# A change to a kernel

A Trainium2 kernel in raw Bass. Each change is traced through the code before it is run; then its result is given, and at the end why.

## The inputs

From the reference program:

~~~python
kernel_name = 'mk_perceiver_d4_seqx_r4_7e44f1'
~~~

The reference program's inputs, by name, type and shape:

~~~text
x: float32 [4, 256, 256]
ctx_1024: float32 [4, 4096, 256]
L0_xattn_Wq: float32 [256, 256]
L0_xattn_Wk: float32 [256, 256]
L0_xattn_Wv: float32 [256, 256]
L0_xattn_Wo: float32 [256, 256]
L0_xattn_q_norm_w: float32 [16]
L0_xattn_k_norm_w: float32 [16]
L0_attn_time_maa_x: float32 [256]
L0_attn_time_maa_w: float32 [256]
L0_attn_time_maa_k: float32 [256]
L0_attn_time_maa_v: float32 [256]
L0_attn_time_maa_r: float32 [256]
L0_attn_time_maa_g: float32 [256]
L0_attn_time_maa_w1: float32 [256, 160]
L0_attn_time_maa_w2: float32 [5, 32, 256]
L0_attn_time_decay: float32 [256]
L0_attn_time_decay_w1: float32 [256, 64]
L0_attn_time_decay_w2: float32 [64, 256]
L0_attn_time_faaaa: float32 [16, 16]
L0_attn_W_r: float32 [256, 256]
L0_attn_W_k: float32 [256, 256]
L0_attn_W_v: float32 [256, 256]
L0_attn_W_g: float32 [256, 256]
L0_attn_W_o: float32 [256, 256]
L0_attn_ln_gamma: float32 [256]
L0_attn_ln_beta: float32 [256]
L0_ffn_gate_w: float32 [64, 256]
L0_ffn_w_gate: float32 [64, 192, 256]
L0_ffn_w_up: float32 [64, 192, 256]
L0_ffn_w_down: float32 [64, 256, 192]
L1_xattn_Wq: float32 [256, 256]
L1_xattn_Wkv: float32 [256, 512]
L1_xattn_Wo: float32 [256, 256]
L1_xattn_rel_bias: float32 [32, 16]
L1_attn_r1_w: float32 [256, 128]
L1_attn_r1_b: float32 [128]
L1_attn_ln_g: float32 [128]
L1_attn_ln_b: float32 [128]
L1_attn_r2_w: float32 [128, 6]
L1_attn_r2_b: float32 [6]
L1_attn_temp: float32 [1]
L1_attn_route_bias: float32 [6]
L1_attn_W1: float32 [6, 256, 384]
L1_attn_b1: float32 [6, 384]
L1_attn_W2: float32 [6, 384, 256]
L1_attn_b2: float32 [6, 256]
L1_ffn_Wg: float32 [16, 256]
L1_ffn_W1: float32 [16, 256, 256]
L1_ffn_b1: float32 [16, 256]
L1_ffn_W2: float32 [16, 256, 256]
L1_ffn_b2: float32 [16, 256]
L1_ffn_W3: float32 [16, 256, 256]
L1_ffn_b3: float32 [16, 256]
L2_xattn_Wq: float32 [256, 256]
L2_xattn_Wk: float32 [256, 256]
L2_xattn_Wv: float32 [256, 256]
L2_xattn_Wo: float32 [256, 256]
L2_attn_W_in: float32 [3072, 256]
L2_attn_b_in: float32 [3072]
L2_attn_W_out: float32 [256, 1024]
L2_attn_b_out: float32 [256]
L2_ffn_ln_g: float32 [256]
L2_ffn_ln_b: float32 [256]
L2_ffn_wq: float32 [256, 256]
L2_ffn_wk: float32 [256, 256]
L2_ffn_wv: float32 [256, 256]
L2_ffn_wo: float32 [256, 256]
L2_ffn_gate_w: float32 [8, 256]
L2_ffn_w1: float32 [8, 256, 1024]
L2_ffn_b1: float32 [8, 1024]
L2_ffn_w2: float32 [8, 1024, 256]
L2_ffn_b2: float32 [8, 256]
L3_xattn_Wq: float32 [256, 256]
L3_xattn_bq: float32 [256]
L3_xattn_Wk: float32 [256, 256]
L3_xattn_bk: float32 [256]
L3_xattn_Wv: float32 [256, 256]
L3_xattn_bv: float32 [256]
L3_xattn_Wp: float32 [256, 256]
L3_xattn_bp: float32 [256]
L3_attn_W_u: float32 [256, 256]
L3_attn_b_u: float32 [256]
L3_attn_W_g: float32 [256, 256]
L3_attn_b_g: float32 [256]
L3_attn_A: float32 [256, 256]
L3_attn_Bm: float32 [256, 256]
L3_attn_Cm: float32 [256, 256]
L3_attn_D: float32 [256]
L3_ffn_W1: float32 [1024, 256]
L3_ffn_b1: float32 [1024]
L3_ffn_W2: float32 [256, 1024]
L3_ffn_b2: float32 [256]
L3_ffn_scale: float32 []
~~~

## The kernel

This version passes the check below. Parts that the changes do not touch are left out, as marked.

~~~python
from contextlib import ExitStack, contextmanager
import math
import concourse.bass as bass
from concourse import mybir
F32 = mybir.dt.float32
BF16 = mybir.dt.bfloat16
ALU = mybir.AluOpType
ACT = mybir.ActivationFunctionType
AX = mybir.AxisListType
P = 128
B, T, C = 4, 256, 256
N = B * T
TT = N // P
CT = C // P
S = 4096
KT = S // P
KC = 512
BANK = 512
H, D = 16, 16
HT = P // D
class Core:
    def __init__(self, nc, ctx, dram):
        self.nc, self.ctx, self.dram = nc, ctx, dram
        sb = lambda name, shape, dt=F32: ctx.enter_context(nc.sbuf_tensor(name, shape, dt))
        self.x = sb("x_tok", [P, TT, C])
        self.xn = sb("xn_tok", [P, TT, C])
        self.xnT = sb("xn_feat", [P, CT, N])
        self.ident = sb("ident", [P, P])
        self.ones = sb("ones", [P, P])
        self.identb = sb("identb", [P, P], BF16)
        self.fold = sb("fold", [P, 32])
# ... lines 32 to 37 stand in the diff
            return ctx.enter_context(self.nc.sbuf_tensor(f"t{self.count}", shape, dt))
        return tensor
@contextmanager
def phase(core, *names):
    nc = core.nc
    core.count += 1
    sems = [nc.alloc_semaphore(f"p{core.count}_{n}") for n in names]
# ... lines 45 to 48 left out
def chain(engine, sem):
    count = [0]
    def link(instruction):
        count[0] += 1
        instruction.then_inc(sem, 1)
        engine.wait_ge(sem, count[0])
    return link
def load(core, pairs):
    with phase(core, "landed") as (block, landed):
        @block.sync
        def _(sp):
            for dst, src in pairs:
                sp.dma_start(dst, src).then_inc(landed, 16)
            sp.wait_ge(landed, 16 * len(pairs))
def ktiles(ap):
    return ap.rearrange("(k p) n -> p k n", p=P)
def layer_norm(core, src, dst, dstT, loads=(), eps=1e-5, gain=None, shift=None, bias=None,
               constants=()):
    nc, ps = core.nc, core.ps
    with ExitStack() as c:
        sb = core.allocator(c)
        stats, mv, rstd = sb([P, TT, 6]), sb([P, TT, 2]), sb([P, TT])
        with phase(core, "landed", "stats_done", "agg", "var_ready", "root_done", "rstd_done", "norm_done",
# ... lines 72 to 74 left out
            def _(sp):
                for d, s in loads:
                    sp.dma_start(d, s).then_inc(landed, 16)
                if loads:
                    sp.wait_ge(landed, 16 * len(loads))
# ... lines 80 to 96 left out
                def _(pool):
                    link = chain(pool, set_done)
                    for d, value in constants:
                        link(nc.gpsimd.memset(d, value))
            if bias is not None:
                @block.gpsimd
                def _(pool):
                    pool.wait_ge(landed, 16 * len(loads))
                    for t in range(TT):
                        pool.wait_ge(norm_done, t + 1)
                        nc.gpsimd.tensor_tensor(src[:, t, :], src[:, t, :], bias, ALU.add)
            @block.tensor
            def _(pe):
                for t in range(TT):
                    pe.wait_ge(norm_done, t + 1)
                    for k in range(CT):
                        nc.tensor.transpose(ps[:, CT * (t // 4) + k, (t % 4) * P:(t % 4 + 1) * P],
                                            dst[:, t, k * P:(k + 1) * P], core.ident[:, :]).then_inc(turned, 1)
# ... lines 115 to 129 left out
def linear_features(core, w, x, kt, mt, finish, engine="scalar", cols=N):
    nc, ps = core.nc, core.ps
# ... lines 132 to 150 left out
def linear_tokens(core, x, w, kt, m, finish, engine="vector", tiles=TT):
    nc, ps = core.nc, core.ps
# ... lines 153 to 170 left out
def add_to_residual(core):
    return lambda t, product: core.nc.vector.tensor_tensor(core.x[:, t, :], product, core.x[:, t, :], ALU.add)
def setup(core):
    nc, d = core.nc, core.dram
    load(core, [(core.ident[:, :], d["c_ident"]), (core.block16[:, :], d["c_block16"]),
                (core.fold[:, :], d["c_fold"]),
                (core.x[:, :, :], d["x"].rearrange("b (t p) c -> p (b t) c", p=P))])
    with phase(core) as (block,):
# ... lines 179 to 184 stand in the diff
    with phase(core, "stored") as (block, stored):
        @block.sync
        def _(sp):
            sp.dma_start(out.rearrange("b (t p) c -> p (b t) c", p=P), core.x[:, :, :]).then_inc(stored, 16)
            sp.wait_ge(stored, 16)
def l3_ffn(core):
    nc, d, ps = core.nc, core.dram, core.ps
    HID = 1024
    MT = HID // P
    with ExitStack() as c:
        sb = core.allocator(c)
# ... lines 196 to 210 left out
        layer_norm(core, core.x, core.xn, core.xnT, loads=[
            (w1[:, :, :], ktiles(d["L3_ffn_W1"])), (w2[:, :, :], ktiles(d["L3_ffn_W2"])),
            (b1[:, :], d["L3_ffn_b1"]), (b2[:, :], d["L3_ffn_b2"]),
            (scale[:, :], d["L3_ffn_scale"]),
            (rowmask[:, :, 0], d["c_eye4"]), (blockmask[:, :], d["c_block4"])], bias=b2[:, :])
        tok = lambda b, first: xnd[b, first:first + 8, :].rearrange("(i two) c -> i two c", two=2)[:, 0, :]
        with phase(core, "out_tok", "in_tok", "w") as (block, out_tok, in_tok, w):
            @block.sync
            def _(sp):
                sp.dma_start(xnd.rearrange("b (t p) c -> p (b t) c", p=P), core.xn[:, :, :]).then_inc(out_tok, 16)
# ... lines 221 to 245 left out
            def _(pe):
                for b in range(B):
                    for k in range(CT):
                        mm = nc.tensor.matmul(ps[0:4, b, 0:T], od1[:, b, k, :], core.xnT[:, k, b * T:(b + 1) * T],
                                              start=k == 0, stop=k == CT - 1)
                mm.then_inc(ready, 1)
            @block.scalar
            def _(act):
                act.wait_ge(ready, 1)
                nc.scalar.copy(p1[:, :].rearrange("p (b t) -> p b t", b=B), ps[0:4, 0:4, 0:T])
# ... lines 256 to 269 left out
            def _(act):
                for i, (m, b) in enumerate(tiles):
                    act.wait_ge(product_ready, i + 1)
                    nc.scalar.activation(h[:, m, b * T:(b + 1) * T], ps[:, i % 8, 0:T], ACT.Gelu,
                                         bias=b1[:, m:m + 1]).then_inc(bank_free, 1)
# ... lines 275 to 284 left out
            def _(act):
                act.wait_ge(ready, 1)
                nc.scalar.copy(g[:, :].rearrange("p (b t) -> p b t", b=B), ps[0:16, 0:4, 0:T])
# ... lines 288 to 297 left out
            def _(dve):
                for t in range(TT):
                    dve.wait_ge(product_ready, t + 1)
                    nc.vector.tensor_tensor(core.x[:, t, :], ps[:, t, 0:C], core.x[:, t, :], ALU.add)
def l3_attn(core):
    nc, d, ps = core.nc, core.dram, core.ps
    LEVELS = int(math.log2(T))
    with ExitStack() as c:
        sb = core.allocator(c)
# ... lines 307 to 311 left out
        layer_norm(core, core.x, core.xn, core.xnT, loads=[
            (wu[:, :, :], ktiles(d["L3_attn_W_u"])), (wg[:, :, :], ktiles(d["L3_attn_W_g"])),
            (wb[:, :, :], ktiles(d["L3_attn_Bm"])), (wc[:, :, :], ktiles(d["L3_attn_Cm"])),
            (bu[:, :], d["L3_attn_b_u"]), (bg[:, :], d["L3_attn_b_g"]), (dd[:, :], d["L3_attn_D"]),
            (power[0][:, 0, :, :], ktiles(d["L3_attn_A"])), (power[0][:, 1, :, :], ktiles(d["L3_attn_AT"]))], bias=dd[:, :])
# ... lines 317 to 323 left out
            def _(dve):
                for k in range(CT):
                    nc.vector.tensor_tensor(u[:, k, :], u[:, k, :], gate[:, k, :], ALU.mult)
# ... lines 327 to 370 left out
def l3_xattn(core):
    nc, d, ps = core.nc, core.dram, core.ps
    CH = KC // P
    with ExitStack() as c:
        sb = core.allocator(c)
# ... lines 376 to 387 left out
        layer_norm(core, core.x, core.xn, core.xnT, loads=[
            (wq[:, :, :], ktiles(d["L3_xattn_Wq"])), (wp[:, :, :], ktiles(d["L3_xattn_Wp"])),
            (wkv[:, :, :], ktiles(d["L3_xattn_Wkv"])),
            (bq[:, :], d["L3_xattn_bq"]), (bp[:, :], d["L3_xattn_bp"]), (bkv[:, :], d["L3_xattn_bkv"])],
            bias=bp[:, :])
# ... lines 393 to 433 left out
        pairs = [(ch, i) for ch in range(S // KC) for i in range(CH // 2)]
        with phase(core) as (block,):
            @block.gpsimd
            def _(pool):
                nc.gpsimd.memset(v[:, :, :, :, P:P + 1], 1.0)
        with nc.Fori(0, B) as b:
            names = ["landed_even", "landed_odd", "product_ready", "k_biased", "max_done", "centred", "exp_done",
                     "sum_done", "inverted", "k_ready", "v_ready", "kv_done"]
            with phase(core, *names) as (block, landed_even, landed_odd, product_ready, k_biased, max_done, centred,
                                         exp_done, sum_done, inverted, k_ready, v_ready, kv_done):
                landed = (landed_even, landed_odd)
# ... lines 445 to 515 left out
                def _(pool):
                    for j in range(len(pairs)):
                        pool.wait_ge(max_done, j + 1)
                        nc.gpsimd.tensor_tensor(h2(ek[:, j % 4]), h2(ek[:, j % 4]), spread2(ksmall[:, 0, j % 2]),
                                                ALU.subtract).then_inc(centred, 1)
# ... lines 521 to 558 left out
def l0_attn(core):
    nc, d, ps = core.nc, core.dram, core.ps
    FIVE, TM, TD = 5, 32, 64
    EPS = 1e-5 * 8 ** 2
    with ExitStack() as c:
        sb = core.allocator(c)
# ... lines 565 to 568 left out
        with ExitStack() as c2:
# ... lines 570 to 577 left out
            layer_norm(core, core.x, core.xn, core.xnT, loads=[
# ... lines 579 to 581 left out
                (decay[:, :], d["L0_attn_decay"]), (u[:, :], d["L0_attn_u"]),
                (gamma[:, :], d["L0_attn_gamma"]), (beta[:, :], d["L0_attn_beta"]),
                (sel[:, :, :], d["c_sel"]), (wo[:, :, :], ktiles(d["L0_attn_W_o"]))]
# ... lines 585 to 590 stand in the diff
                    for f in range(CT):
                        x = seq(core.xnT, f)
                        nc.vector.tensor_tensor(seq(xx, f)[:, :, 1:], x[:, :, 0:T - 1], x[:, :, 1:], ALU.subtract)
                        link(nc.vector.tensor_scalar(seq(xx, f)[:, :, 0:1], x[:, :, 0:1], -1.0, None, ALU.mult))
                        nc.vector.scalar_tensor_tensor(out=mixed[:, f, :], in0=xx[:, f, :], scalar=maa[:, 0, f:f + 1],
                                                       in1=core.xnT[:, f, :], op0=ALU.mult, op1=ALU.add)
# ... lines 597 to 607 left out
                def _(act):
                    for part, width in ((0, P), (1, TM)):
                        for n in range(2):
                            act.wait_ge(ready, 2 * part + n + 1)
                            nc.scalar.activation(m[0:width, part, n * BANK:(n + 1) * BANK],
                                                 ps[0:width, 2 * part + n, :], ACT.Tanh)
            def mix(i):
                base, part = (TM * i, 0) if i < 4 else (0, 1)
                with phase(core, "ready", "w") as (block, ready, w):
                    @block.tensor
                    def _(pe):
                        for f in range(CT):
                            for n in range(2):
                                nc.tensor.matmul(ps[:, 2 * f + n, :], w2[base:base + TM, part, f * P:(f + 1) * P],
                                                 m[base:base + TM, part, n * BANK:(n + 1) * BANK],
                                                 start=True, stop=True, tile_position=(base, 0)).then_inc(ready, 1)
# ... lines 624 to 672 left out
            def _(dve):
                for f in range(CT):
                    nc.vector.scalar_tensor_tensor(out=bonus[:, f, :], in0=r[:, f, :], scalar=u[:, f:f + 1],
                                                   in1=k[:, f, :], op0=ALU.mult, op1=ALU.mult)
                nc.vector.memset(scan[:, :, :, 0:1], 0.0)
        linear_block(core, core.block16, bonus, lambda f, n, q: nc.vector.tensor_tensor(
            at(y, f, n), q, at(v, f, n), ALU.mult), "vector")
        units = [(f, n, i) for f in range(CT) for n in range(2) for i in range(D)]
# ... lines 681 to 711 left out
            def _(pool):
                for j, (f, n, i) in enumerate(units):
                    pool.wait_ge(bank_free, j + 1)
                    if j >= 1:
                        pool.wait_ge(summed, j)
                    nc.gpsimd.tensor_tensor(at(y, f, n), at(y, f, n), prod[:, j % 3, :], ALU.add).then_inc(summed, 1)
# ... lines 718 to 721 left out
            def _(dve):
                for f in range(CT):
                    nc.vector.tensor_tensor(y[:, f, :], t1[:, f, :], t1[:, f, :], ALU.mult)
# ... lines 725 to 728 left out
            def _(act):
                for f in range(CT):
                    nc.scalar.activation(bonus[:, f, :], bonus[:, f, :], ACT.Sqrt).then_inc(root, 1)
# ... lines 732 to 743 left out
    nc, ps = core.nc, core.ps
# ... lines 745 to 747 left out
        def _(pe):
            for i, (f, n) in enumerate(tiles):
                nc.tensor.matmul(ps[:, i, :], w[:, :], x[:, f, n * BANK:(n + 1) * BANK], start=True,
                                 stop=True).then_inc(ready, 1)
# ... lines 752 to 759 left out
def pick_top(core, dve, link, scores, left, top, few):
    nc = core.nc
    for t in range(TT):
        last = nc.vector.max(top[:, t, :], scores[:, t, :])
# ... lines 764 to 766 left out
    for t in range(TT):
        last = nc.vector.match_replace(left[:, t, :], top[:, t, :], scores[:, t, :], -2.0)
    link(last)
def expert_bias(core, weights, bias, e):
    nc, ps = core.nc, core.ps
    with ExitStack() as c:
        wT = core.allocator(c)([e, N])
        with phase(core, "turned", "copied", "ready") as (block, turned, copied, ready):
# ... lines 775 to 784 left out
            def _(act):
                for half in range(2):
                    act.wait_ge(turned, 4 * half + 4)
                    nc.scalar.copy(wT[:, half * BANK:(half + 1) * BANK], ps[0:e, half, :]).then_inc(copied, 1)
            @block.vector
            def _(dve):
                for t in range(TT):
                    dve.wait_ge(ready, t // 2 * 2 + 2)
                    nc.vector.tensor_tensor(core.x[:, t, :], ps[:, 2 + t // 2, (t % 2) * C:(t % 2 + 1) * C],
                                            core.x[:, t, :], ALU.add)
def l0_ffn(core):
    nc, d, ps = core.nc, core.dram, core.ps
    E, F, PICK = 64, 192, 8
    with ExitStack() as c:
        sb = core.allocator(c)
        gate = sb([P, CT, E])
        s, left, weights = sb([P, TT, E]), sb([P, TT, E]), sb([P, TT, E])
        top, small = sb([P, TT, 8]), sb([P, 3, TT, 1])
        layer_norm(core, core.x, core.xn, core.xnT, loads=[(gate[:, :, :], ktiles(d["L0_ffn_gate_w"]))])
        linear_tokens(core, core.xnT, gate, CT, E, lambda t, q: nc.vector.tensor_copy(s[:, t, :], q))
        spread = lambda i: small[:, i].to_broadcast([P, TT, E])
        with phase(core, "centred", "exp_done", "w") as (block, centred, exp_done, w):
            @block.vector
            def _(dve):
                link = chain(dve, w)
                link(nc.vector.tensor_reduce(small[:, 0, :, 0], s[:, :, :], AX.X, ALU.max))
                nc.vector.tensor_tensor(s[:, :, :], s[:, :, :], spread(0), ALU.subtract).then_inc(centred, 1)
# ... lines 812 to 819 left out
                link(nc.vector.tensor_scalar(left[:, :, :], left[:, :, :], -1.0, None, ALU.is_le))
                link(nc.vector.tensor_tensor(weights[:, :, :], s[:, :, :], left[:, :, :], ALU.mult))
                nc.vector.tensor_tensor(weights[:, :, :], weights[:, :, :], spread(2), ALU.mult)
            @block.scalar
# ... lines 824 to 950 stand in the diff
    FT = F // P
    with ExitStack() as c:
        sb = core.allocator(c)
        r1w, r2w = sb([P, CT, HR]), sb([HR, E])
        rows = sb([P, HR])
# ... lines 956 to 958 left out
        hr, hn, hT = sb([P, TT, HR]), sb([P, TT, HR]), sb([P, N])
        s, left, weights = sb([P, TT, PAD]), sb([P, TT, PAD]), sb([P, TT, E])
        top, small = sb([P, TT, 8]), sb([P, 3, TT, 1])
# ... lines 962 to 965 left out
        layer_norm(core, core.x, core.xn, core.xnT, loads=[
            (r1w[:, :, :], ktiles(d["L1_attn_r1_w"])), (r2w[:, :], d["L1_attn_r2_w"]), (rows[:, :], d["L1_attn_r1_b"]),
            (lng[:, :], d["L1_attn_ln_g"]), (lnb[:, :], d["L1_attn_ln_b"]), (r2b[:, :], d["L1_attn_r2_b"]),
            (route_bias[:, :], d["L1_attn_route_bias"]), (temp[:, :], d["L1_attn_temp"]),
            (b1[:, :, :], d["L1_attn_b1"]), (b2[:, :], d["L1_attn_b2"]),
            (w1[0][:, :, :], ktiles(d["L1_attn_W1"][0])), (w2[0][:, :, :], ktiles(d["L1_attn_W2"][0]))])
        linear_tokens(core, core.xnT, r1w, CT, HR, lambda t, q: nc.vector.tensor_tensor(
            hr[:, t, :], q, rows[:, :], ALU.add))
        with phase(core, "w", "var_ready", "root_done", "norm_done", "turned", "gelu_done", "logits", "exp_done",
# ... lines 975 to 977 left out
            def _(dve):
# ... lines 979 to 987 left out
                for t in range(TT):
                    nc.vector.tensor_scalar(hn[:, t, :], hr[:, t, :], mv[:, t, 0:1], rstd[:, t:t + 1],
                                            ALU.subtract, ALU.mult).then_inc(norm_done, 1)
# ... lines 991 to 1029 left out
        with nc.Fori(0, E // 2) as q:
            with phase(core, "w_b", "refilled", "up_ready", "h_ready", "down_ready", "down_used") as (
                    block, w_b, refilled, up_ready, h_ready, down_ready, down_used):
                units = [(e, m, n) for e in range(2) for m in range(FT) for n in range(2)]
# ... lines 1034 to 1081 left out
def l1_ffn(core):
    nc, d, ps = core.nc, core.dram, core.ps
    E, G, I, PICK, PICKG, ROUTE = 16, 4, 256, 4, 2, 2.5
    IT, GP = I // P, 16
    with ExitStack() as c:
        sb = core.allocator(c)
        gate = sb([P, CT, E])
        s, masked, left, weights = (sb([P, TT, E]) for _ in range(4))
        gs, gleft = sb([P, TT, GP]), sb([P, TT, GP])
        top, small = sb([P, TT, 8]), sb([P, TT, 1])
# ... lines 1092 to 1094 left out
        gate_h, h = sb([P, 2, BANK]), sb([P, 2, IT, N])
        layer_norm(core, core.x, core.xn, core.xnT, loads=[
            (gate[:, :, :], ktiles(d["L1_ffn_Wg"])), (b1[:, :, :], d["L1_ffn_b1"]), (b3[:, :, :], d["L1_ffn_b3"]),
            (b2[:, :], d["L1_ffn_b2"]),
            (w13[0][:, :, :, :], d["L1_ffn_W13"][0]), (w2[0][:, :, :], ktiles(d["L1_ffn_W2"][0]))])
# ... lines 1100 to 1187 left out
    nc, ps = core.nc, core.ps
    total = sum(w for _, w in spans)
    with ExitStack() as c:
        sb = core.allocator(c)
# ... lines 1192 to 1264 left out
def l2_attn(core):
    nc, d, ps = core.nc, core.dram, core.ps
    HD = 64
    M = H * HD // P
    with ExitStack() as c:
        sb = core.allocator(c)
        w_in, w_out = sb([P, CT, 3 * H * HD]), sb([P, M, C])
        b_qk, b_v, b_out = sb([P, 2 * M]), sb([P, H * HD]), sb([P, C])
        cos, sin, turn = sb([P, T]), sb([P, T]), sb([P, P])
# ... lines 1274 to 1277 left out
        layer_norm(core, core.x, core.xn, core.xnT, loads=[
            (w_in[:, :, :], ktiles(d["L2_attn_W_in"])), (w_out[:, :, :], ktiles(d["L2_attn_W_out"])),
            (b_qk[:, :], d["L2_attn_b_qk"]), (b_v[:, :], d["L2_attn_b_v"]), (b_out[:, :], d["L2_attn_b_out"]),
            (cos[:, :], d["c_cos64"]), (sin[:, :], d["c_sin64"]), (turn[:, :], d["c_turn64"]),
            (causal_wide[:, :], d["c_causal"])])
        with phase(core, "w") as (block, w):
            @block.vector
            def _(dve):
                nc.vector.tensor_copy(identb[:, :], core.ident[:, :])
                nc.vector.tensor_copy(causal[:, :], causal_wide[:, :])
                nc.vector.tensor_scalar(b_qk[:, 0:M], b_qk[:, 0:M], HD ** -0.5, None, ALU.mult)
                for t in range(TT):
                    nc.vector.tensor_tensor(core.x[:, t, :], core.x[:, t, :], b_out[:, :], ALU.add)
# ... lines 1291 to 1361 left out
                def _(pe):
                    for t in range(2):
                        for m in range(M):
                            mm = nc.tensor.matmul(ps[:, t, 0:C], o[:, m, t * P:(t + 1) * P], w_out[:, m, :],
                                                  start=m == 0, stop=m == M - 1)
                        mm.then_inc(ready, 1)
                @block.vector
                def _(dve):
                    for t in range(2):
                        dve.wait_ge(ready, t + 1)
                        x = core.x[:, bass.ds(2 * b + t, 1), :]
                        nc.vector.tensor_tensor(x, ps[:, t:t + 1, 0:C], x, ALU.add)
def l2_ffn(core):
    nc, d, ps = core.nc, core.dram, core.ps
    NH, HD, E, FD, TPE = 32, 8, 8, 1024, 64
    FT = FD // P
    with ExitStack() as c:
        sb = core.allocator(c)
# ... lines 1380 to 1393 left out
                def _(pool):
                    nc.gpsimd.memset(vz[:, :, :, :], 0.0)
# ... lines 1396 to 1520 left out
def project_first(core, wq, queries, q_rope, scale, wk, wv, context, keys, v, k_rope):
    nc, ps = core.nc, core.ps
    rope = q_rope is not None
    with ExitStack() as c_:
        sb = core.allocator(c_)
# ... lines 1526 to 1533 left out
        with phase(core, *names) as (block, ctx_a, ctx_b, tab_a, tab_b, product, high_done, rest_done, middle_done,
# ... lines 1535 to 1537 left out
            QC, C_ALL = N // KC, N // KC + S // KC
# ... lines 1539 to 1700 left out
        self.core, self.w, self.w_v, self.v, self.source, self.dest = core, w, w_v, v, source, dest
# ... lines 1702 to 1710 left out
        self.ctx_in, self.tab_in, self.stored = (ctx_a, ctx_b), (tab_a, tab_b), (stored_a, stored_b)
        self.chunks, self.units = S // KC, CT * S // KC
# ... lines 1713 to 1727 left out
        for slot in range(2):
# ... lines 1729 to 1732 left out
        mm = self.core.nc.tensor.matmul(self.out, self.w[:, k, f * P:(f + 1) * P], self.ctx[:, c % 2, k, :],
                                        start=k == 0, stop=k == CT - 1)
# ... lines 1735 to 1822 left out
    for part, (first, count) in enumerate(K_RUNS):
        src = keys[part, h * D:(h + 1) * D, :].unsqueeze(0).to_broadcast([count, D, S])
# ... lines 1825 to 1828 left out
def attend_context(core, keys, v, qstack, kstack, bias, att, coming=None):
    nc, ps = core.nc, core.ps
# ... lines 1831 to 1845 left out
        sb = core.allocator(c)
# ... lines 1847 to 2084 left out
                def _(pool):
                    for u in range(new.units):
                        if rope:
                            new.rotate(pool, u)
                        new.low_parts(pool, u)
def output_product(core, att, attT, wo, b, moved=None, first=None):
    nc, ps = core.nc, core.ps
# ... lines 2092 to 2096 left out
            def _(sp):
                queries, keys, qstack, kstack = first
                sp.dma_start(qstack[0:SHIFT], queries).then_inc(landed, 16)
                load_keys(sp, keys, kstack, 0, landed)
                sp.wait_ge(landed, 16 * (1 + KEY_DMAS))
# ... lines 2102 to 2115 left out
        def _(act):
            act.wait_ge(turned, 1)
            nc.scalar.copy(attT[:, :, :], ps[:, 0:CT, 0:T]).then_inc(copied, 1)
            if moved:
                nc.scalar.copy(moved[1][:, CUT:CUT2], moved[0][:, CUT:CUT2])
        if moved:
            @block.gpsimd
            def _(pool):
                nc.gpsimd.tensor_copy(moved[1][:, CUT2:], moved[0][:, CUT2:])
# ... lines 2125 to 2132 left out
def attend_by_key(core, keys, v, qstack, kstack, att, coming=None):
    nc, ps = core.nc, core.ps
# ... lines 2135 to 2138 left out
        sb = core.allocator(c)
# ... lines 2140 to 2289 left out
                def _(pool):
                    for u in range(new.units):
                        new.low_parts(pool, u)
def context_attention(core, prefix, by_key=False, scale=1.0, rope=False, bias=False):
    nc, d = core.nc, core.dram
    queries, keys = d["scratch_q"], d["scratch_k"]
    with ExitStack() as c:
        sb = core.allocator(c)
# ... lines 2298 to 2305 left out
        if rope:
            qw, kw, turn, eps = sb([P, 1]), sb([P, 1]), sb([P, P]), sb([P, 1])
# ... lines 2308 to 2329 left out
            def _(sp):
                sp.dma_start(qstack[0:SHIFT], of_batch(0)[0]).then_inc(landed, 16)
                load_keys(sp, keys[0], k97, 0, landed)
                sp.wait_ge(landed, 16 * (1 + KEY_DMAS))
# ... lines 2334 to 2336 left out
def distance_bias(core, prefix, by_key, by_query):
    nc, d, ps = core.nc, core.dram, core.ps
    W = 4 * P
    HB = BANK // P
    with ExitStack() as c:
        sb = core.allocator(c)
        table, onehot, rows, mirror = sb([32, H]), sb([32, W]), sb([H, W]), sb([P, P])
# ... lines 2344 to 2367 left out
            def _(act):
                act.wait_ge(ready, 1)
                nc.scalar.copy(rows[:, :], ps[0:H, 0, :]).then_inc(copied, 1)
                for n, (i, g) in enumerate(banks):
                    act.wait_ge(key_ready, n + 1)
                    nc.scalar.copy(by_key[:, i, g * HB:(g + 1) * HB, :], ps[:, 4 + n % 4, :]).then_inc(key_copied, 1)
# ... lines 2374 to 2384 left out
            def _(dve):
                for n, (i, g) in enumerate(banks):
                    dve.wait_ge(query_ready, n + 1)
                    nc.vector.tensor_copy(by_query[:, i, g * HB:(g + 1) * HB, :],
                                          ps[:, n % 4, :]).then_inc(query_copied, 1)
# ... lines 2390 to 2395 left out
def lay_out(i):
    import numpy as np
    cont = np.ascontiguousarray
    T_ = lambda a: cont(np.swapaxes(a, -1, -2))
    col = lambda a: cont(a.reshape(-1, P).T)
    spread = lambda a: cont(np.broadcast_to(a.reshape(1, -1), (P, a.size)))
    again = lambda a: np.concatenate([a, a[:1]], 0)
# ... lines 2403 to 2415 left out
    o["L0_attn_maa"] = cont(np.stack([col(i["L0_attn_time_maa_" + n]) for n in "xwkvrg"], 1))
    o["L0_attn_w1"] = i["L0_attn_time_maa_w1"]
    o["L0_attn_w2"] = i["L0_attn_time_maa_w2"].reshape(-1, C)
    o["L0_attn_wd1"], o["L0_attn_wd2"] = i["L0_attn_time_decay_w1"], i["L0_attn_time_decay_w2"]
    o["L0_attn_decay"], o["L0_attn_u"] = col(i["L0_attn_time_decay"]), col(i["L0_attn_time_faaaa"])
    o["L0_attn_gamma"], o["L0_attn_beta"] = col(i["L0_attn_ln_gamma"]), col(i["L0_attn_ln_beta"])
# ... lines 2422 to 2433 stand in the diff
    o["L1_attn_r1_b"] = spread(i["L1_attn_r1_b"])
    o["L1_attn_ln_g"], o["L1_attn_ln_b"] = col(i["L1_attn_ln_g"]), col(i["L1_attn_ln_b"])
    for n in ("r2_b", "route_bias", "temp"):
        a = i["L1_attn_" + n].reshape(1, -1)
        o["L1_attn_" + n] = cont(np.broadcast_to(a, (P, a.shape[1])))
    expert_col = lambda a: cont(a.reshape(a.shape[0], -1, P).transpose(2, 0, 1))
# ... lines 2440 to 2477 left out
    half = np.arange(D // 2) * 2
    for n, theta, length in (("q", 32.0, T), ("k", 1000.0, S)):
        freqs = np.float32(theta) ** (-half.astype(np.float32) / np.float32(D))
        ang = freqs[:, None] * np.arange(length, dtype=np.float32)[None, :]
        table = np.stack([np.tile(f(ang), (2 * HT, 1)) for f in (np.cos, np.sin)], 1).astype(np.float32)
# ... lines 2483 to 2496 left out
def perceiver(nc, dram, out, stages=STAGES):
    with ExitStack() as ctx:
        core = Core(nc, ctx, dram)
# ... lines 2500 to 2503 left out
def declare(nc, arrays):
    dram = {k: nc.dram_tensor("in_" + k, v.shape, mybir.dt.from_np(v.dtype), kind="ExternalInput").ap()
            for k, v in arrays.items()}
    dram["scratch_tok"] = nc.dram_tensor("scratch_tok", (B, T, C), F32, kind="Internal").ap()
# ... lines 2508 to 2514 stand in the diff
    import numpy as np
    from concourse import bacc
# ... lines 2517 to 2519 left out
    dram, out = declare(nc, arrays)
# ... lines 2521 to 2523 left out
~~~

## The check

Each version is built for the chip and then run in the instruction-level simulator with its race detector on. The run must end, and the outputs must be finite and agree with the reference within bounds. A version can fail by a data race, a semaphore race, a deadlock, NaN or inf, wrong values, a read of memory that it has not written, or a refusal by the build. The simulator fills memory that was never written with NaN and refuses most reads of bytes that still belong to an earlier tile. The race detector takes semaphore waits and drains, with what follows from them, as order. Queue order serves between TensorE's matmuls and transposes, except in the row-tile case below; on another engine it does not order a compute instruction's write after an earlier compute instruction's read, whatever the distance. It also counts as data races, when nothing orders them, two engines on one PSUM bank and 32-partition quadrant, reads included; two matmuls from different row tiles of one tiling mode into one bank and quadrant; and two Pool instructions in which different Q7 cores both read or both write the same 16 partitions, the cores being counted from each operand's start partition. A wait on an engine's compute instruction covers its earlier compute instructions. Most reads of SBUF or PSUM bytes last written under another tensor's name are refused, padding included.

## Change 1, to the kernel above

~~~diff
--- before.py
+++ after.py
@@ -32,6 +32,8 @@
         self.block16 = sb("block16", [P, P])
         self.ps = ctx.enter_context(nc.psum_tensor("banks", [P, 8, BANK], F32))
         self.count = 0
+        self.zeros = sb("zeros", [P, C])
+        self.cleared = nc.alloc_semaphore("cleared")
     def allocator(self, ctx):
         def tensor(shape, dt=F32):
             self.count += 1
@@ -179,6 +181,7 @@
         @block.vector
         def _(dve):
             nc.vector.memset(core.ones[:, :], 1.0)
+            nc.vector.memset(core.zeros[:, :], 0.0)
             nc.vector.tensor_copy(core.identb[:, :], core.ident[:, :])
 def store(core, out):
     nc = core.nc
@@ -585,6 +588,10 @@
                 + [(proj[:, i, :, :], ktiles(d["L0_attn_W_" + n])) for i, n in enumerate("rkvg")])
             seq = lambda tile, f: tile[:, f, :].rearrange("p (b t) -> p b t", b=B)
             with phase(core, "w") as (block, w):
+                @block.sync
+                def _(sp):
+                    sp.dma_start(d["scratch_placed"].rearrange("(p n) c -> p n c", p=P),
+                                 core.zeros[:, :].unsqueeze(1).to_broadcast([P, P - 1, C])).then_inc(core.cleared, 16)
                 @block.vector
                 def _(dve):
                     link = chain(dve, w)
@@ -824,127 +831,221 @@
             def _(act):
                 act.wait_ge(centred, 1)
                 nc.scalar.activation(s[:, :, :], s[:, :, :], ACT.Exp).then_inc(exp_done, 1)
-        sparse_experts(core, weights, E)
-def sparse_experts(core, weights, E):
+        routed_experts(core, s, left, weights, E)
+def routed_experts(core, scores, mask, weights, E):
     nc, d, ps = core.nc, core.dram, core.ps
-    HT3 = 3
-    AHEAD = 2
-    ORDER = (2, 0, 1)
+    F, PICK = 192, 8
+    FH = F // 2
+    TILES = N * PICK // P + E - 1
+    MAGIC = 12582912.0
+    XS, WS, YS, GS = 4, 4, 3, 8
+    placed_rows, made_rows = d["scratch_placed"], d["scratch_made"]
     with ExitStack() as c:
         sb = core.allocator(c)
-        wgu = [sb([P, CT, 2, HT3 * P]) for _ in range(AHEAD)]
-        wd = [sb([P, HT3, C]) for _ in range(AHEAD)]
-        shares = [sb([P, N]) for _ in range(AHEAD)]
-        gs = sb([P, 3, BANK])
-        h = sb([P, AHEAD, HT3, N])
-        wT = sb([E, N])
-        def share_loads(pair, slot):
-            return [(shares[slot][64 * i:64 * i + 64, :],
-                     d["scratch_w"][bass.ds(2 * pair + i, 1), :].to_broadcast([64, N])) for i in range(2)]
-        with phase(core, "turned", "copied", "stored", "landed") as (block, turned, copied, stored, landed):
+        below, column, expert = sb([P, P]), sb([P, 1]), sb([P, 1])
+        table = sb([1, P], mybir.dt.int32)
+        total, run, place = sb([P, TT, E]), sb([P, TT, E]), sb([P, TT, E])
+        ones, count, last, base, over = (sb([P, E]) for _ in range(5))
+        top, share = sb([P, TT, PICK]), sb([P, PICK, TT])
+        slot = sb([P, TT, PICK], mybir.dt.uint32)
+        same = sb([P, 2, TT, E])
+        w = [sb([P, CT * 2 * F + 2 * C]) for _ in range(WS)]
+        rows, rowsT = sb([P, XS, C]), sb([P, 2, CT, P])
+        gate_h, h, hT = sb([P, 2, F]), sb([P, 2, F]), sb([FH, 2, 2, P])
+        y, got = sb([P, YS, C]), sb([P, GS, C])
+        with phase(core, "landed", "counted", "w", "expert_done", "expert_row") as (
+                block, landed, counted, w_, expert_done, expert_row):
+            @block.sync
+            def _(sp):
+                sp.dma_start(below[:, :], d["c_below"]).then_inc(landed, 16)
+                sp.dma_start(column[:, :], d["c_column"]).then_inc(landed, 16)
             @block.tensor
             def _(pe):
+                pe.wait_ge(landed, 32)
+                nc.tensor.matmul(ps[:, 0, :], core.ones[:, :], mask[:, :, :], start=True, stop=True).then_inc(counted, 1)
+                nc.tensor.matmul(ps[:, 1, :], below[:, :], mask[:, :, :], start=True, stop=True).then_inc(counted, 1)
+                pe.wait_ge(expert_done, 1)
+                nc.tensor.matmul(ps[0:1, 2, 0:P], expert[:, :], core.ident[:, :], start=True,
+                                 stop=True).then_inc(expert_row, 1)
+            @block.vector
+            def _(dve):
+                link = chain(dve, w_)
+                nc.vector.memset(ones[:, :], 1.0)
+                link(nc.vector.memset(run[:, 0, :], 0.0))
+                dve.wait_ge(counted, 2)
+                for t in range(1, TT):
+                    link(nc.vector.tensor_tensor(run[:, t, :], ps[:, 0, (t - 1) * E:t * E], run[:, t - 1, :], ALU.add))
+                link(nc.vector.tensor_tensor(count[:, :], ps[:, 0, (TT - 1) * E:TT * E], run[:, TT - 1, :], ALU.add))
+                link(nc.vector.tensor_scalar(count[:, :], count[:, :], 1.0 / P, (P - 1) / P - 0.5 + 0.5 / P, ALU.mult,
+                                             ALU.add))
+                link(nc.vector.tensor_scalar(count[:, :], count[:, :], MAGIC, None, ALU.add))
+                link(nc.vector.tensor_scalar(count[:, :], count[:, :], MAGIC, None, ALU.subtract))
+                link(nc.vector.tensor_tensor_scan(last[:, :], ones[:, :], count[:, :], 0.0, ALU.mult, ALU.add))
+                link(nc.vector.tensor_scalar(over[:, :], last[:, :], column[:, 0:1], None, ALU.is_le))
+                link(nc.vector.tensor_reduce(expert[:, :], over[:, :], AX.X, ALU.add))
+                nc.vector.tensor_scalar(expert[:, :], expert[:, :], float(E - 1), None, ALU.min).then_inc(expert_done, 1)
+                link(nc.vector.tensor_tensor(base[:, :], last[:, :], count[:, :], ALU.subtract))
+                link(nc.vector.tensor_scalar(base[:, :], base[:, :], float(P), 1.0, ALU.mult, ALU.add))
+                link(nc.vector.tensor_tensor(place[:, :, :], ps[:, 1, :].rearrange("p (t e) -> p t e", e=E), run[:, :, :],
+                                             ALU.add))
+                link(nc.vector.tensor_tensor(place[:, :, :], place[:, :, :],
+                                             base[:, :].unsqueeze(1).to_broadcast([P, TT, E]), ALU.add))
+                link(nc.vector.tensor_tensor(place[:, :, :], place[:, :, :], mask[:, :, :], ALU.mult))
                 for t in range(TT):
-                    nc.tensor.transpose(ps[0:E, t // 4, (t % 4) * P:(t % 4 + 1) * P], weights[:, t, :],
-                                        core.ident[:, :]).then_inc(turned, 1)
+                    made = nc.vector.max(top[:, t, :], place[:, t, :])
+                link(made)
+                nc.vector.tensor_scalar(slot[:, :, :], top[:, :, :], -1.0, None, ALU.add)
+                dve.wait_ge(expert_row, 1)
+                nc.vector.tensor_copy(table[:, :], ps[0:1, 2, 0:P])
+        names = ["placed", "rows_a", "rows_b", "rows_c", "rows_d", "w_a", "w_b", "w_c", "w_d", "turned", "rows_copied",
+                 "up_ready", "silu_done", "h_ready", "h_turned", "h_copied", "down_ready", "y_ready", "kept_a", "kept_b",
+                 "kept_c", "share_done", "got_a", "got_b", "got_c", "got_d", "got_e", "got_f", "got_g",
+                 "got_h", "added"]
+        with phase(core, *names) as (
+                block, placed, rows_a, rows_b, rows_c, rows_d, w_a, w_b, w_c, w_d, turned, rows_copied, up_ready,
+                silu_done, h_ready, h_turned, h_copied, down_ready, y_ready, kept_a, kept_b, kept_c, share_done, got_a,
+                got_b, got_c, got_d, got_e, got_f, got_g, got_h, added):
+            rows_in, w_in, kept = (rows_a, rows_b, rows_c, rows_d), (w_a, w_b, w_c, w_d), (kept_a, kept_b, kept_c)
+            got_in = (got_a, got_b, got_c, got_d, got_e, got_f, got_g, got_h)
+            pairs = [(t, k) for t in range(TT) for k in range(PICK)]
+            up_w = lambda i, k: w[i % WS][:, k * 2 * F:(k + 1) * 2 * F]
+            down_w = lambda i, f: w[i % WS][0:FH, CT * 2 * F + f * C:CT * 2 * F + (f + 1) * C]
+            @block.sync
+            def _(sp):
+                for i in range(TILES):
+                    e = sp.value_load(table[0:1, i:i + 1], min_val=0, max_val=E - 1)
+                    if i >= WS:
+                        sp.wait_ge(down_ready, i - WS + 1)
+                    sp.dma_start(w[i % WS][:, :], d["L0_ffn_w"][bass.ds(e, 1)].rearrange("o p n -> (o p) n")
+                                 ).then_inc(w_in[i % WS], 16)
+            @block.gpsimd
+            def _(pool):
+                pool.wait_ge(core.cleared, 16)
+                for t, k in pairs:
+                    nc.gpsimd.indirect_dma_start(
+                        out=placed_rows, out_offset=bass.IndirectOffsetOnAxis(ap=slot[:, t, k:k + 1], axis=0),
+                        in_=core.xn[:, t, :], in_offset=None).then_inc(placed, 16)
+                pool.wait_ge(placed, 16 * len(pairs))
+                def fetch(i):
+                    if i >= XS:
+                        pool.wait_ge(turned, i - XS + 1)
+                    nc.gpsimd.dma_start(rows[:, i % XS, :], placed_rows[i * P:(i + 1) * P, :]).then_inc(rows_in[i % XS], 16)
+                for i in range(XS - 1):
+                    fetch(i)
+                for i in range(TILES):
+                    if i + XS - 1 < TILES:
+                        fetch(i + XS - 1)
+                    pool.wait_ge(y_ready, i + 1)
+                    nc.gpsimd.dma_start(made_rows[i * P:(i + 1) * P, :], y[:, i % YS, :]).then_inc(kept[i % YS], 16)
+                for s in range(YS):
+                    pool.wait_ge(kept[s], 16 * len(range(s, TILES, YS)))
+                for j, (t, k) in enumerate(pairs):
+                    if j >= GS:
+                        pool.wait_ge(added, j - GS + 1)
+                    nc.gpsimd.indirect_dma_start(
+                        out=got[:, j % GS, :], out_offset=None, in_=made_rows,
+                        in_offset=bass.IndirectOffsetOnAxis(ap=slot[:, t, k:k + 1], axis=0)).then_inc(got_in[j % GS], 16)
+            @block.tensor
+            def _(pe):
+                def turn(i):
+                    pe.wait_ge(rows_in[i % XS], 16 * (i // XS + 1))
+                    if i >= 2:
+                        pe.wait_ge(rows_copied, i - 1)
+                    for k in range(CT):
+                        mm = nc.tensor.transpose(ps[:, i % 2, k * P:(k + 1) * P], rows[:, i % XS, k * P:(k + 1) * P],
+                                                 core.ident[:, :])
+                    mm.then_inc(turned, 1)
+                def up(i):
+                    pe.wait_ge(w_in[i % WS], 16 * (i // WS + 1))
+                    pe.wait_ge(rows_copied, i + 1)
+                    if i >= 2:
+                        pe.wait_ge(h_ready, i - 1)
+                    for k in range(CT):
+                        mm = nc.tensor.matmul(ps[:, 2 + i % 2, 0:2 * F], rowsT[:, i % 2, k, :], up_w(i, k), start=k == 0,
+                                              stop=k == CT - 1)
+                    mm.then_inc(up_ready, 1)
+                def turn_h(i):
+                    pe.wait_ge(h_ready, i + 1)
+                    if i >= 2:
+                        pe.wait_ge(h_copied, i - 1)
+                    for f in range(2):
+                        mm = nc.tensor.transpose(ps[0:FH, 4 + i % 2, f * P:(f + 1) * P], h[:, i % 2, f * FH:(f + 1) * FH],
+                                                 core.ident[:, :])
+                    mm.then_inc(h_turned, 1)
+                def down(i):
+                    pe.wait_ge(h_copied, i + 1)
+                    if i >= 2:
+                        pe.wait_ge(y_ready, i - 1)
+                    for f in range(2):
+                        mm = nc.tensor.matmul(ps[:, 6 + i % 2, 0:C], hT[:, i % 2, f, :], down_w(i, f), start=f == 0,
+                                              stop=f == 1)
+                    mm.then_inc(down_ready, 1)
+                turn(0)
+                for i in range(TILES + 2):
+                    if i + 1 < TILES:
+                        turn(i + 1)
+                    if 0 <= i - 2 < TILES:
+                        down(i - 2)
+                    if i < TILES:
+                        up(i)
+                    if 0 <= i - 1 < TILES:
+                        turn_h(i - 1)
             @block.scalar
             def _(act):
-                for half in range(2):
-                    act.wait_ge(turned, 4 * half + 4)
-                    nc.scalar.copy(wT[:, half * BANK:(half + 1) * BANK], ps[0:E, half, :]).then_inc(copied, 1)
-            @block.sync
-            def _(sp):
-                sp.dma_start(wgu[0][:, :, :, :], d["L0_ffn_wgu"][0]).then_inc(landed, 16)
-                sp.dma_start(wd[0][:, :, :], d["L0_ffn_wd"][0]).then_inc(landed, 16)
-                sp.wait_ge(copied, 2)
-                sp.dma_start(d["scratch_w"][0:E], wT[:, :]).then_inc(stored, 16)
-                sp.dma_start(d["scratch_w"][E:E + 2], wT[0:2, :]).then_inc(stored, 16)
-                sp.wait_ge(stored, 32)
-                for dst, src in share_loads(0, 0):
-                    sp.dma_start(dst, src).then_inc(landed, 16)
-                sp.wait_ge(landed, 64)
-        UPS = 2 * HT3
-        DOWNS = 3 * TT
-        with nc.Fori(0, E // (2 * AHEAD)) as q:
-            with phase(core, "wgu_b", "wd_b", "shares_b", "refilled", "up_ready", "silu_done", "shared", "h_ready",
-                       "down_ready", "down_used") as (block, wgu_b, wd_b, shares_b, refilled, up_ready, silu_done,
-                                                      shared, h_ready, down_ready, down_used):
-                units = [(e, j, n) for e in range(AHEAD) for j in ORDER for n in range(2)]
-                downs = [(e, j, t) for e in range(AHEAD) for j in ORDER for t in range(TT)]
-                @block.sync
-                def _(sp):
-                    sp.dma_start(wgu[1][:, :, :, :], d["L0_ffn_wgu"][AHEAD * q + 1]).then_inc(wgu_b, 16)
-                    for dst, src in share_loads(AHEAD * q + 1, 1):
-                        sp.dma_start(dst, src).then_inc(shares_b, 16)
-                    sp.dma_start(wd[1][:, :, :], d["L0_ffn_wd"][AHEAD * q + 1]).then_inc(wd_b, 16)
-                    sp.wait_ge(up_ready, 2 * UPS)
-                    sp.dma_start(wgu[0][:, :, :, :], d["L0_ffn_wgu"][AHEAD * q + 2]).then_inc(refilled, 16)
-                    sp.wait_ge(shared, 2)
-                    for dst, src in share_loads(AHEAD * q + 2, 0):
-                        sp.dma_start(dst, src).then_inc(refilled, 16)
-                    sp.wait_ge(down_ready, DOWNS)
-                    sp.dma_start(wd[0][:, :, :], d["L0_ffn_wd"][AHEAD * q + 2]).then_inc(refilled, 16)
-                    sp.wait_ge(refilled, 64)
-                @block.tensor
-                def _(pe):
-                    for i, (e, j, n) in enumerate(units):
-                        if i == UPS:
-                            pe.wait_ge(wgu_b, 16)
+                def copy_rows(i):
+                    act.wait_ge(turned, i + 1)
+                    if i >= 2:
+                        act.wait_ge(up_ready, i - 1)
+                    nc.scalar.copy(rowsT[:, i % 2, :, :], ps[:, i % 2, 0:C].rearrange("p (k t) -> p k t", k=CT)
+                                   ).then_inc(rows_copied, 1)
+                copy_rows(0)
+                for i in range(TILES + 2):
+                    if i + 1 < TILES:
+                        copy_rows(i + 1)
+                    if 0 <= i - 2 < TILES:
+                        j = i - 2
+                        act.wait_ge(down_ready, j + 1)
+                        if j >= YS:
+                            act.wait_ge(kept[j % YS], 16 * (j // YS))
+                        nc.scalar.copy(y[:, j % YS, :], ps[:, 6 + j % 2, 0:C]).then_inc(y_ready, 1)
+                    if i < TILES:
+                        act.wait_ge(up_ready, i + 1)
                         if i >= 2:
-                            pe.wait_ge(h_ready, i - 1)
-                        for kind in range(2):
-                            for k in range(CT):
-                                mm = nc.tensor.matmul(ps[:, 2 * (i % 2) + kind, :],
-                                                      wgu[e][:, k, kind, j * P:(j + 1) * P],
-                                                      core.xnT[:, k, n * BANK:(n + 1) * BANK],
-                                                      start=k == 0, stop=k == CT - 1)
-                            mm.then_inc(up_ready, 1)
-                    for i, (e, j, t) in enumerate(downs):
-                        if i == 0:
-                            pe.wait_ge(h_ready, UPS)
-                        if i == DOWNS:
-                            pe.wait_ge(h_ready, 2 * UPS)
-                            pe.wait_ge(wd_b, 16)
-                        if i >= 4:
-                            pe.wait_ge(down_used, i - 3)
-                        nc.tensor.matmul(ps[:, 4 + i % 4, 0:C], h[:, e, j, t * P:(t + 1) * P], wd[e][:, j, :],
-                                         start=True, stop=True).then_inc(down_ready, 1)
-                @block.scalar
-                def _(act):
-                    for i, (e, j, n) in enumerate(units):
-                        act.wait_ge(up_ready, 2 * i + 1)
-                        if i >= 3:
-                            act.wait_ge(h_ready, i - 2)
-                        nc.scalar.activation(gs[:, i % 3, :], ps[:, 2 * (i % 2), :], ACT.Silu).then_inc(silu_done, 1)
-                @block.gpsimd
-                def _(pool):
-                    for i, (e, j, n) in enumerate(units):
-                        if j == 2:
-                            if e == 1 and n == 0:
-                                pool.wait_ge(shares_b, 32)
-                            pool.wait_ge(silu_done, i + 1)
-                            nc.gpsimd.tensor_tensor(gs[:, i % 3, :], gs[:, i % 3, :],
-                                                    shares[e][:, n * BANK:(n + 1) * BANK], ALU.mult).then_inc(shared, 1)
-                @block.vector
-                def _(dve):
-                    for i, (e, j, n) in enumerate(units):
+                            act.wait_ge(h_ready, i - 1)
+                        nc.scalar.activation(gate_h[:, i % 2, :], ps[:, 2 + i % 2, 0:F], ACT.Silu).then_inc(silu_done, 1)
+            @block.vector
+            def _(dve):
+                for k in range(PICK):
+                    if k >= 1:
+                        dve.wait_ge(share_done, 3 * k)
+                    nc.vector.tensor_tensor(same[:, 0, :, :], place[:, :, :], top[:, :, k:k + 1].to_broadcast([P, TT, E]),
+                                            ALU.is_equal).then_inc(share_done, 1)
+                    dve.wait_ge(share_done, 3 * k + 1)
+                    nc.vector.tensor_tensor(same[:, 1, :, :], same[:, 0, :, :], weights[:, :, :],
+                                            ALU.mult).then_inc(share_done, 1)
+                    dve.wait_ge(share_done, 3 * k + 2)
+                    nc.vector.tensor_reduce(share[:, k, :], same[:, 1, :, :], AX.X, ALU.add).then_inc(share_done, 1)
+                for i in range(TILES + 1):
+                    if i < TILES:
                         dve.wait_ge(silu_done, i + 1)
-                        dve.wait_ge(up_ready, 2 * i + 2)
-                        if j == 2:
-                            dve.wait_ge(shared, 2 * e + n + 1)
-                        nc.vector.tensor_tensor(h[:, e, j, n * BANK:(n + 1) * BANK], gs[:, i % 3, :],
-                                                ps[:, 2 * (i % 2) + 1, :], ALU.mult).then_inc(h_ready, 1)
-                    for i, (e, j, t) in enumerate(downs):
-                        dve.wait_ge(down_ready, i + 1)
-                        if i >= TT:
-                            dve.wait_ge(down_used, i - TT + 1)
-                        product, x = ps[:, 4 + i % 4, 0:C], core.x[:, t, :]
-                        if j == 2:
-                            nc.vector.tensor_tensor(x, product, x, ALU.add).then_inc(down_used, 1)
-                        else:
-                            nc.vector.scalar_tensor_tensor(out=x, in0=product,
-                                                           scalar=weights[:, t, bass.ds(2 * AHEAD * q + 2 * e + j, 1)],
-                                                           in1=x, op0=ALU.mult, op1=ALU.add).then_inc(down_used, 1)
+                        if i >= 2:
+                            dve.wait_ge(h_turned, i - 1)
+                        nc.vector.tensor_tensor(h[:, i % 2, :], ps[:, 2 + i % 2, F:2 * F], gate_h[:, i % 2, :],
+                                                ALU.mult).then_inc(h_ready, 1)
+                    if i >= 1:
+                        j = i - 1
+                        dve.wait_ge(h_turned, j + 1)
+                        if j >= 2:
+                            dve.wait_ge(down_ready, j - 1)
+                        nc.vector.tensor_copy(hT[:, j % 2, :, :], ps[0:FH, 4 + j % 2, 0:C].rearrange(
+                            "p (f t) -> p f t", f=2)).then_inc(h_copied, 1)
+                dve.wait_ge(share_done, 3 * PICK)
+                for j, (t, k) in enumerate(pairs):
+                    dve.wait_ge(got_in[j % GS], 16 * (j // GS + 1))
+                    if k >= 1:
+                        dve.wait_ge(added, j)
+                    nc.vector.scalar_tensor_tensor(out=core.x[:, t, :], in0=got[:, j % GS, :], scalar=share[:, k, t:t + 1],
+                                                   in1=core.x[:, t, :], op0=ALU.mult, op1=ALU.add).then_inc(added, 1)
 def l1_attn(core):
     nc, d, ps = core.nc, core.dram, core.ps
     E, F, HR, PICK, PAD = 6, 384, 128, 2, 16
@@ -2422,12 +2523,13 @@
     for n in "rkvgo":
         o["L0_attn_W_" + n] = i["L0_attn_W_" + n]
     o["L0_ffn_gate_w"] = T_(i["L0_ffn_gate_w"])
-    def paired(w):
-        w = w.reshape(32, 2, 192, -1)
-        return np.concatenate([w[:, :, 0:P].reshape(32, 2 * P, -1), w[:, :, P:].reshape(32, P, -1)], 1)
-    gu = np.stack([paired(i["L0_ffn_w_gate"]), paired(i["L0_ffn_w_up"])], 1)
-    o["L0_ffn_wgu"] = again(gu.reshape(32, 2, 3 * P, CT, P).transpose(0, 4, 3, 1, 2))
-    o["L0_ffn_wd"] = again(paired(T_(i["L0_ffn_w_down"])).reshape(32, 3, P, C).transpose(0, 2, 1, 3))
+    gu = np.concatenate([i["L0_ffn_w_gate"], i["L0_ffn_w_up"]], 1)
+    gu = gu.transpose(0, 2, 1).reshape(64, CT, P, 2 * 192).transpose(0, 2, 1, 3).reshape(64, P, -1)
+    down = T_(i["L0_ffn_w_down"]).reshape(64, 2, 96, C).transpose(0, 2, 1, 3).reshape(64, 96, 2 * C)
+    down = np.concatenate([down, np.zeros((64, 32, 2 * C), np.float32)], 1)
+    o["L0_ffn_w"] = np.concatenate([gu, down], 2)
+    o["c_below"] = np.triu(np.ones((P, P), np.float32), 1)
+    o["c_column"] = np.arange(P, dtype=np.float32).reshape(P, 1)
     for n in ("r1_w", "r2_w", "b2"):
         o["L1_attn_" + n] = i["L1_attn_" + n]
     o["L1_attn_W1"], o["L1_attn_W2"] = again(i["L1_attn_W1"]), again(i["L1_attn_W2"])
@@ -2508,7 +2610,8 @@
     dram["scratch_bias"] = nc.dram_tensor("scratch_bias", (H, 4 * P), F32, kind="Internal").ap()
     dram["scratch_q"] = nc.dram_tensor("scratch_q", (6, D, H, N), BF16, kind="Internal").ap()
     dram["scratch_k"] = nc.dram_tensor("scratch_k", (B, 3, C, S), BF16, kind="Internal").ap()
-    dram["scratch_w"] = nc.dram_tensor("scratch_w", (66, N), F32, kind="Internal").ap()
+    dram["scratch_placed"] = nc.dram_tensor("scratch_placed", ((P - 1) * P, C), F32, kind="Internal").ap()
+    dram["scratch_made"] = nc.dram_tensor("scratch_made", ((P - 1) * P, C), F32, kind="Internal").ap()
     out = nc.dram_tensor("out", (B, T, C), F32, kind="ExternalOutput").ap()
     return dram, out
 def kernel(**inputs):
~~~

### Trace

1. Hunks in order.
- `Core`: SBUF `zeros` [128,256] F32 (1 KiB per partition) and semaphore `cleared`, both kept for the whole kernel.
- `setup`: one DVE memset of `zeros`.
- `l0_attn`: an SP DMA of zeros into `scratch_placed`, incrementing `cleared`.
- Experts: `sparse_experts` is replaced by `routed_experts`, in two phases: one counts and places (PSUM banks 0-2), the other scatters, computes 127 tiles (banks 0-7) and gathers.
- `lay_out`: `L0_ffn_w` [64,128,1280], `c_below`, `c_column`.
- `declare`: `scratch_placed` and `scratch_made`, each [127*128, 256]; `scratch_w` goes.

2. Clearing. `rearrange("(p n) c -> p n c", p=P)` on 16256 rows gives [128,127,256], which matches the broadcast source. Each engine gets about 1016 runs of 1 KiB, or a small multiple, well under the 65,535 descriptor limit in the Trainium skill's DMA page. `zeros` is written in `setup` in an earlier phase and never rewritten. Does the clear precede the scatter? It is not waited for in its own phase, but `pool.wait_ge(core.cleared, 16)` precedes the first scatter. `cleared` has exactly one increment of 16, so only complete landing meets the wait.

3. Counts. `left` is turned to 0/1 by the `is_le -1.0` line, with 8 ones per token. PE multiplies by `core.ones` (N = 8*64 = 512, one bank) and by `below`, `triu(...,1)`, so output m sums k<m, an exclusive prefix. PE waits `landed` 32, DVE waits `counted` 2. Is `column` read by DVE without a wait? DVE has passed `counted`, which PE raises only after `landed` 32, so the order follows.

4. Rounding up. count/128 + 127/128 - 0.5 + 0.5/128: count 0 gives 0.496, to 0; count 1 gives 0.504, to 1; 128 gives 1.496, to 1; 129 gives 1.504, to 2. Adding and removing 1.5*2^23 in two separate fp32 writes rounds correctly. Sum of tiles is at most 64+63 = 127, equal to `TILES` and to P-1 row blocks.

5. Expert table. `last` is the inclusive running count; `over` counts experts with last <= p, which is the expert owning tile p, capped at 63. The reduce is linked before the `min` rewrites `expert`. PE waits `expert_done`, writes bank 2 at partition 0; DVE waits `expert_row` before copying to int32. DVE meanwhile reads bank 1, a different bank. The first 127 of 128 entries are used.

6. Places. `base` = 128*(last-count)+1; `place` is prefix + run + base, masked. Chosen entries are at least 1 and distinct, so `max` over 64 returns exactly the eight. `slot` = top-1 lies in 0..16255, exact in fp32 and fit for uint32. The eight max instructions are covered by `link(made)`. `slot` and `table` are consumed only in the following phase.

7. Chain hazards. `run[t]` reads `run[t-1]` after a link; `ones` is covered by the linked memset after it; the in-place updates of `count`, `base`, `place` are each linked. `expert`'s last write has no link, but later DVE lines do not touch it. Closed.

8. Scatter. 64 indirect DMAs share `placed`, with the only wait being the full 1024. The destination rows are disjoint: each (token, k) has its own row. Would two writes into `scratch_placed` be unordered? They are unordered, but name different bytes; a detector that took the whole DRAM operand for each scatter would object. The printed text does not show how an indirect operand is recorded, and on real addresses no bytes overlap. `core.xn` is the normalised token array that feeds `xnT`; no gain is passed here, so it is the right source.

9. Rows ring, XS=4. Fetch i waits `turned >= i-3`, so tile i-4 has been transposed; PE had waited for its `rows_in` by then. At i=4: turned 1. At i=126: turned 123. One DMA per semaphore is in flight. Every row is written: the whole of `scratch_placed` was cleared, so padding rows are finite zeros.

10. Weights ring, WS=4. SP loads tile i after `down_ready >= i-3`, so both `up` and `down` of tile i-4 are complete. PE waits `w_in` 16*(i//4+1). `value_load` reads a table already complete from the prior phase. Layout: columns k*384 hold 192 gate then 192 up; down at 768+f*256 on 96 partitions. `lay_out` stacks [P, CT, 384] and [96, 2, 256] zero-padded to 128 rows: same order, 1280 columns. `turn_h` transposes h columns f*96, matching `reshape(64, 2, 96, C)`.

11. PSUM. Banks i%2, 2+i%2, 4+i%2, 6+i%2. `turn(i)` waits `rows_copied >= i-1`, `up(i)` waits `h_ready >= i-1`, `turn_h(i)` waits `h_copied >= i-1`, `down(i)` waits `y_ready >= i-1`: tile i-2's readers are finished each time. ACT and DVE both read bank 2+i%2, but DVE first waits `silu_done >= i+1`. Each accumulation chain has a bank to itself, 384 or 256 columns. The two transposes in a bank use disjoint columns and do not add.

12. SBUF rings. `rowsT` waits `up_ready >= i-1`; `gate_h` waits `h_ready >= i-1`; `h` waits `h_turned >= i-1`; `hT` waits `down_ready >= j-1`. `y` has three slots: at j=3 ACT waits kept[0] 16, at j=126 kept[0] 672, being 42 stores. A further store cannot fill that count, since store j waits `y_ready >= j+1`.

13. Is there a cycle? PE iteration i runs turn(i+1), down(i-2), up(i), turn_h(i-1). At i=5: turn(6) needs fetch(6), which Pool issues in its trip 3 after y_ready 3, made from down(2) in PE trip 4. down(3) needs hT(3), after h(4), after silu(4), which ACT issues after y(2); all use PE trip 4. up(5) needs copy_rows(5), first in ACT trip 4. turn_h(4) needs h(4). Nothing points forward.

14. Ends of the pipeline. i=127 performs down(125), turn_h(126); i=128 performs down(126). ACT's trips match; DVE's range(128) finishes hT(126). Prologue: turn(0), then copy_rows(0), start without outside needs beyond Pool's three fetches.

15. Shares. The three DVE steps per k wait share_done 3k, 3k+1, 3k+2, so both `same` halves are protected against rewriting under an earlier read. Equality finds the single matching expert; `weights` supplies its share. The final wait is 24.

16. Gather. Pool waits 43, 42, 42 stores times 16 before reading `made_rows`; all 127 tiles were stored. Gather j waits `added >= j-7`, so the buffer of j-8 is consumed. DVE waits its own buffer's semaphore, and for k>=1 `added >= j`, ordering the updates of `core.x[:, t, :]`; k=0 touches a fresh t.

17. Legality and space. GpSimd has only DMAs here, never PSUM. All SBUF pairs start at partition 0. The new weight ring is 20 KiB and the old function's buffers vanish; `zeros` adds 1 KiB elsewhere, where totals are left out. Names and the semaphore tuple agree: 31 each.

18. Forecast. No ordered pair, count or layout was found broken. The riskiest new access is the unsynchronised set of scatters, closed on real bytes by distinct `slot` values and by `pool.wait_ge(placed, 16 * len(pairs))` before any fetch. Remaining doubts are how the detector records indirect writes and unseen SBUF totals. A pass is expected.

Verdict before the run: it passes the check (chance of passing: 73 in 100).

### Result

The version passed the check. It also gave the right result on a Trainium2 chip.

## Why change 1 passed

A near version failed with a data race:

~~~text
RaceCondition: Single-core race (core 0)
WRITE(t128) without proper synchronization with prior op WRITE(t128) which is DVE instruction #2195, but this WRITE is only synchronized with DVE instructions through #2194.
Prior Instruction I-11413 : DVE TensorCopy wait:S[p145_w]>=16 out=[dt.float32@t128_set:[[64, 128], [1, 1]]] in=[dt.float32@t120_set:[[1, 128], [1, 1]]]  update:S[p145_expert_done]++1
Current Instruction I-11414 : DVE TensorTensor out=[dt.float32@t128_set:[[64, 128], [1, 64]]] in=[dt.float32@t127_set:[[64, 128], [1, 64]], dt.float32@t126_set:[[64, 128], [1, 64]]] op=AluOpType.subtract  update:S[p145_w]++1
~~~

From that version to this one (the hunks that bear on the fault; 8 others are left out):

~~~diff
--- before.py
+++ after.py
@@ -878,6 +884,5 @@
                 link(nc.vector.tensor_scalar(over[:, :], last[:, :], column[:, 0:1], None, ALU.is_le))
                 link(nc.vector.tensor_reduce(expert[:, :], over[:, :], AX.X, ALU.add))
-                link(nc.vector.tensor_scalar(expert[:, :], expert[:, :], float(E - 1), None, ALU.min))
-                nc.vector.tensor_copy(base[:, 0:1], expert[:, :]).then_inc(expert_done, 1)
+                nc.vector.tensor_scalar(expert[:, :], expert[:, :], float(E - 1), None, ALU.min).then_inc(expert_done, 1)
                 link(nc.vector.tensor_tensor(base[:, :], last[:, :], count[:, :], ALU.subtract))
                 link(nc.vector.tensor_scalar(base[:, :], base[:, :], float(P), 1.0, ALU.mult, ALU.add))
~~~

The near version broke in the DVE chain of the counting phase, where one instruction must signal PE with `expert_done` and so carries no `link`. In the passing code that is the `min` into `expert`. The next line, `link(nc.vector.tensor_tensor(base[:, :], last[:, :], count[:, :], ALU.subtract))`, writes `base` for the first time and reads only `last` and `count`, both linked earlier. No later DVE line touches `expert`, and PE reads it after `pe.wait_ge(expert_done, 1)`.

The near version linked the `min` and put an unlinked `nc.vector.tensor_copy(base[:, 0:1], expert[:, :])` behind it, with the `expert_done` increment. The message names the pair: I-11413, that TensorCopy, and I-11414, the subtract, both writing t128, the tensor behind `base`. The subtract was synchronized only through DVE instruction #2194, while the copy was #2195. Removing the copy removes the earlier write.

The rule is in the message: a second write on DVE must be synchronized with the first, and queue order did not count. The VectorE page of the Trainium skill likewise warns that the drain does not make same-engine read-after-write safe; it measures no write after write. The message settles nothing about the near version on a chip; no chip run of it is shown.

The trace in hindsight. The forecast was right. Step 7 decided it: "`expert`'s last write has no link, but later DVE lines do not touch it", which is exactly the place where the near version failed. The result settles the two doubts of step 18: the detector accepted the scatters, and the build found the SBUF space. Steps 8 and 17 left those two open, one resting on how an indirect operand is recorded, the other on left-out totals. The chip run adds that the result is right on hardware.

To carry over. Where one instruction in a linked DVE chain spends its increment on another engine's semaphore, check that no later DVE instruction reads or rewrites its output, or overwrites what it reads, before some wait or an explicit drain covers it.
